# A change to a kernel

A Trainium2 kernel in Tile for eight cores. Each change is traced through the code before it is run; then its result is given, and at the end why.

## The kernel

This version passes the check below.

~~~python
from concourse import mybir
BF = mybir.dt.bfloat16
F32 = mybir.dt.float32
AF = mybir.ActivationFunctionType
ALU = mybir.AluOpType
AX = mybir.AxisListType
GROUPS = [list(range(8))]
def input_shard_spec():
    A = ("core_a", "core_b", "hbm")
    return {
        "x": (A, None, None, None),
        "L0_ffn_experts_w1": (A, None, None),
        "L0_ffn_experts_w2": (A, None, None),
        "L0_ffn_shared_w1": (A, None),
        "L0_ffn_shared_w2": (None, A),
    }
def kernel(tc, ins, outs):
    with tc.sbuf_pool(name="sb", bufs=1) as sb, tc.sbuf_pool(
        name="wk", bufs=2
    ) as wk, tc.sbuf_pool(name="fw", bufs=5) as fw, tc.psum_pool(
        name="pk", bufs=1
    ) as pk, tc.psum_pool(name="pw", bufs=6) as pw:
        body(tc, ins, outs, sb, wk, fw, pk, pw)
def body(tc, ins, outs, sb, wk, fw, pk, pw):
    nc = tc.nc
    T = 74
    NCH = 4
    NWARM = 9
    def work(shape, dt, name):
        return pw.tile(shape, dt, name=name, tag="w")
    locs = sb.tile([128, 512], BF, name="locs")
    loc = [sb.tile([128, 1024], BF, name=f"loc{c}") for c in range(NCH)]
    als = sb.tile([128, 8, 512], BF, name="als")
    al = [sb.tile([128, 8, 1024], BF, name=f"al{c}") for c in range(NCH)]
    og = [sb.tile([T, 8, 256], BF, name=f"og{p}") for p in range(2)]
    XK = [sb.tile([128, 2, 6, 96], BF, name=f"XK{p}") for p in range(2)]
    Wp = sb.tile([128, 2, 2, 1024], BF, name="Wp")
    w1 = sb.tile([128, 8, 256], BF, name="w1")
    w2 = sb.tile([128, 2, 1024], BF, name="w2")
    sw1 = sb.tile([128, 256], BF, name="sw1")
    sw2 = sb.tile([128, 2, 128], BF, name="sw2")
    wat = {n: sb.tile([128, 2, 256], BF, name="w_" + n) for n in ("Wq", "Wk", "Wv", "Wo")}
    bc2 = sb.tile([2, 256], BF, name="bc2")
    bo = sb.tile([1, 256], BF, name="bo")
    bet = sb.tile([T, 4], BF, name="bet")
    gwn = sb.tile([8, 256], BF, name="gwn")
    mzs = sb.tile([128, 2, 65], BF, name="mzs")
    MZ = sb.tile([128, 2, 130], F32, name="MZ")
    Ib = sb.tile([128, 128], BF, name="Ib")
    If = sb.tile([128, 128], F32, name="If")
    warm = sb.tile([128, 512], BF, name="warm")
    tiny = sb.tile([1, 2], F32, name="tiny")
    nc.vector.memset(warm[:].bitcast(F32), 0.0)
    nc.vector.memset(tiny[:], 0.0)
    nc.gpsimd.memset(Ib[:], 1.0)
    nc.gpsimd.affine_select(
        out=Ib[:], in_=Ib[:], pattern=[[-1, 128]], compare_op=ALU.is_equal,
        fill=0.0, base=0, channel_multiplier=1,
    )
    ind = sb.tile([2, 128], BF, name="ind")
    nc.gpsimd.memset(ind[:], 1.0)
    nc.gpsimd.affine_select(
        out=ind[:, 0:72], in_=ind[:, 0:72], pattern=[[0, 72]],
        compare_op=ALU.is_equal, fill=0.0, base=0, channel_multiplier=1,
    )
    nc.gpsimd.affine_select(
        out=ind[:, 72:128], in_=ind[:, 72:128], pattern=[[0, 56]],
        compare_op=ALU.is_equal, fill=0.0, base=-1, channel_multiplier=1,
    )
    xkf = [XK[p][32:64].rearrange("q i g w -> q (i g w)").bitcast(F32) for p in range(2)]
    nc.vector.memset(xkf[0], 0.0)
    nc.vector.memset(Wp[:, :, :, 760:1024], 0.0)
    nc.vector.memset(xkf[1], 0.0)
    nc.vector.memset(MZ[:], 0.0)
    wps_ = work([128, 512], F32, "warm_ps")
    for _ in range(NWARM):
        nc.tensor.matmul(wps_[:], warm[:, 0:128], warm[:], start=True, stop=True)
    x = ins["x"]
    def load_x(eng, b, c):
        eng.dma_start(
            out=XK[b // 2][16 * c : 16 * c + 16, b % 2],
            in_=x[b, c].rearrange("(gh i) w -> i gh w", i=16),
        )
    def load_a(eng, n):
        eng.dma_start(
            out=wat[n][:], in_=ins["L0_attn_" + n].rearrange("(m p) d -> p m d", p=128)
        )
    wps = ins["L0_tok_W"].rearrange("(m p) f -> p m f", p=128)
    nc.sync.dma_start(out=Wp[:, 0, 0, 0:768], in_=wps[:, 0])
    nc.scalar.dma_start(out=Wp[:, 1, 0, 0:768], in_=wps[:, 1])
    for c in range(3):
        load_x(nc.sync, 0, c)
        load_x(nc.scalar, 1, c)
    nc.gpsimd.dma_start(out=bc2[0:1], in_=ins["L0_tok_b"][None, :])
    nc.gpsimd.dma_start(out=bc2[1:2], in_=ins["cls_tok"][0])
    for c in range(3):
        load_x(nc.gpsimd, 2, c)
        load_x(nc.gpsimd, 3, c)
    nc.scalar.activation(tiny[:, 1:2], tiny[:, 0:1], AF.Exp)
    load_a(nc.sync, "Wq")
    load_a(nc.sync, "Wk")
    nc.sync.dma_start(out=sw1[:], in_=ins["L0_ffn_shared_w1"][:, :])
    nc.sync.dma_start(
        out=sw2[:], in_=ins["L0_ffn_shared_w2"].rearrange("(m p) h -> p m h", p=128)
    )
    w1v = ins["L0_ffn_experts_w1"][0].rearrange("(m p) d -> p m d", p=128)
    w2v = ins["L0_ffn_experts_w2"][0].rearrange("(k p) h -> p k h", p=128)
    nc.sync.dma_start(out=w1[:, 0:4], in_=w1v[:, 0:4])
    nc.sync.dma_start(out=w2[:, :, 0:512], in_=w2v[:, :, 0:512])
    load_a(nc.sync, "Wv")
    nc.sync.dma_start(out=w1[:, 4:8], in_=w1v[:, 4:8])
    nc.sync.dma_start(out=w2[:, :, 512:1024], in_=w2v[:, :, 512:1024])
    load_a(nc.sync, "Wo")
    nc.gpsimd.dma_start(
        out=mzs[:, :, 0:64], in_=ins["L0_attn_mem"].rearrange("(hp hh) d e -> (hh d) hp e", hh=2)
    )
    nc.gpsimd.dma_start(
        out=mzs[:, :, 64:65], in_=ins["L0_attn_z"].rearrange("(hp hh) d e -> (hh d) hp e", hh=2)
    )
    nc.gpsimd.dma_start(
        out=bet[:], in_=ins["L0_attn_betas"].rearrange("a h b c -> (a b c) h").to_broadcast([T, 4])
    )
    nc.gpsimd.dma_start(out=bo[:], in_=ins["L0_attn_bo"][None, :])
    nc.gpsimd.dma_start(out=gwn[:], in_=ins["L0_ffn_gate_w"][:, :])
    half = sb.tile([T, 1], F32, name="half")
    nc.vector.memset(half[:], -0.5)
    ones1 = sb.tile([1, T], BF, name="ones1")
    nc.vector.memset(ones1[:], 1.0)
    nc.scalar.copy(If[:], Ib[:])
    NEG = -1.0e30
    mk = sb.tile([T, T], BF, name="mk")
    nc.gpsimd.memset(mk[:], 0.0)
    def sel(lo, hi, step, op, base, cm, fill=NEG):
        nc.gpsimd.affine_select(
            out=mk[:, lo:hi], in_=mk[:, lo:hi], pattern=[[step, hi - lo]],
            compare_op=op, fill=fill, base=base, channel_multiplier=cm,
        )
    sel(0, 72, -1, ALU.is_ge, 0, 1)
    sel(0, 36, 0, ALU.is_ge, 35, -1)
    sel(0, 72, 0, ALU.is_ge, 71, -1)
    sel(72, 73, 0, ALU.is_ge, 35, -1)
    sel(72, 73, 0, ALU.not_equal, -72, 1, 0.0)
    sel(73, 74, 0, ALU.is_ge, -36, 1)
    sel(73, 74, 0, ALU.not_equal, -72, 1)
    iot_i = sb.tile([T, 8], mybir.dt.int32, name="iot_i")
    nc.gpsimd.iota(iot_i[:], pattern=[[1, 8]], base=0, channel_multiplier=0)
    iot = sb.tile([T, 8], F32, name="iot")
    nc.gpsimd.tensor_copy(iot[:], iot_i[:])
    g = sb.tile([T, 4], F32, name="g")
    g1 = sb.tile([T, 4], F32, name="g1")
    def prep_gates():
        eb = sb.tile([T, 4], F32, name="eb")
        nc.scalar.activation(eb[:], bet[:], AF.Exp, scale=-1.0)
        nc.vector.tensor_scalar(eb[:], eb[:], 1.0, None, ALU.add)
        nc.vector.reciprocal(g[:], eb[:])
        nc.vector.tensor_scalar(g1[:], g[:], -1.0, 1.0, ALU.mult, ALU.add)
        for hh in range(2):
            nc.vector.tensor_copy(
                MZ[64 * hh : 64 * hh + 64, :, 65 * hh : 65 * hh + 65],
                mzs[64 * hh : 64 * hh + 64],
            )
    gwT = sb.tile([128, 2, 8], F32, name="gwT")
    def prep_gw():
        gps = work([128, 2, 8], BF, "gw_ps")
        for k in range(2):
            nc.tensor.transpose(gps[:, k, :], gwn[:, k * 128 : k * 128 + 128], Ib[0:8, 0:8])
        nc.scalar.copy(gwT[:], gps[:])
    WpT = sb.tile([128, 8, 256], BF, name="WpT")
    def shift_w():
        nc.vector.tensor_copy(Wp[:, 0, 1, 0:760], Wp[:, 0, 0, 8:768])
        nc.scalar.copy(Wp[:, 1, 1, 0:760], Wp[:, 1, 0, 8:768])
    def shift_x(p):
        for i in range(2):
            nc.vector.tensor_copy(XK[p][64:112, i, :, 0:88], XK[p][0:48, i, :, 8:96])
    def prep_wp():
        for q in range(4):
            ps = work([128, 2, 256], BF, "wp_ps")
            for m in range(2):
                for j2 in range(2):
                    nc.tensor.transpose(
                        ps[:, j2, m * 128 : m * 128 + 128],
                        Wp[:, m].rearrange("p b f -> p (b f)")[:, q * 2 + j2 :: 16],
                        Ib[:],
                    )
            (nc.scalar.copy if q % 2 else nc.vector.tensor_copy)(WpT[:, 2 * q : 2 * q + 2], ps[:])
    WT = {}
    def prep_attn(n, eng):
        WT[n] = sb.tile([128, 2, 256], F32 if n in ("Wq", "Wk") else BF, name="T_" + n)
        ps = work([128, 2, 256], BF, "wa_ps")
        for k in range(2):
            for m in range(2):
                nc.tensor.transpose(
                    ps[:, k, m * 128 : m * 128 + 128], wat[n][:, m, k * 128 : k * 128 + 128], Ib[:]
                )
        eng(WT[n][:], ps[:])
    def prep_shared(eng):
        ps = work([128, 512], BF, "ws_ps")
        for k in range(2):
            nc.tensor.transpose(ps[:, k * 128 : k * 128 + 128], sw1[:, k * 128 : k * 128 + 128], Ib[:])
            nc.tensor.transpose(ps[:, 256 + k * 128 : 256 + k * 128 + 128], sw2[:, k, :], Ib[:])
        eng(locs[:], ps[:])
    def prep_chunk(c, half):
        if half == 0:
            prep_chunk.ps = work([128, 1024], BF, "wc_ps")
        ps = prep_chunk.ps
        for mm in range(2):
            m = 2 * c + mm
            for k in range(2):
                if half == 0:
                    nc.tensor.transpose(
                        ps[:, k * 256 + mm * 128 : k * 256 + mm * 128 + 128],
                        w1[:, m, k * 128 : k * 128 + 128], Ib[:],
                    )
                else:
                    nc.tensor.transpose(
                        ps[:, 512 + mm * 256 + k * 128 : 512 + mm * 256 + k * 128 + 128],
                        w2[:, k, m * 128 : m * 128 + 128], Ib[:],
                    )
        nc.scalar.copy(loc[c][:, 512 * half : 512 * half + 512], ps[:, 512 * half : 512 * half + 512])
    x2T = [sb.tile([128, 2, T], BF, name=f"x2T{p}") for p in range(2)]
    G = [sb.tile([128, 8, T], BF, name=f"G{p}") for p in range(2)]
    hps = [pk.tile([128, 404], F32, name=f"hp{p}") for p in range(2)]
    hp = [h[0:T, 0:256] for h in hps]
    yp = [h[:, 256:404].rearrange("p (k t) -> p k t", k=2) for h in hps]
    def attention(p):
        scs = []
        nc.tensor.matmul(
            hps[p][:, 0:256], ind[:], bc2[:], start=True, stop=False, skip_group_check=True
        )
        xv = XK[p][0:112].rearrange("q i g w -> q (i g w)")
        for jj in range(8):
            nc.tensor.matmul(
                hps[p][0:72, 0:256], xv[:, jj::16], WpT[0:112, jj, :],
                start=False, stop=(jj == 7), skip_group_check=True,
            )
        yield
        st = wk.tile([T, 6], F32, name="st")
        mv = wk.tile([T, 2], F32, name="mv")
        ve = wk.tile([T, 1], F32, name="ve")
        rs = wk.tile([T, 1], F32, name="rs")
        nc.vector.bn_stats(st[:], hp[p])
        yield
        nc.vector.bn_aggr(mv[:], st[:])
        nc.vector.tensor_scalar(ve[:], mv[:, 1:2], 1e-5, None, ALU.add)
        nc.gpsimd.tensor_tensor(rs[:], ve[:], half[:], ALU.pow)
        yield
        X = wk.tile([T, 256], F32, name="X")
        nc.vector.tensor_scalar(X[:], hp[p], mv[:, 0:1], rs[:], ALU.subtract, ALU.mult)
        yield
        xt = work([128, 2, T], F32, "xt_ps")
        for k in range(2):
            nc.tensor.transpose(xt[:, k, :], X[:, k * 128 : k * 128 + 128], If[0:T, 0:T])
        XTf = wk.tile([128, 2, T], F32, name="XTf")
        XTb = wk.tile([128, 2, T], BF, name="XTb")
        nc.vector.tensor_copy(XTf[:, 0], xt[:, 0])
        nc.scalar.copy(XTf[:, 1], xt[:, 1])
        nc.gpsimd.tensor_copy(XTb[:], XTf[:])
        yield
        qk = work([128, 4, T], F32, "qk_ps")
        for k in range(2):
            for a, n in enumerate(("Wq", "Wk")):
                for m in range(2):
                    nc.tensor.matmul(
                        qk[:, 2 * a + m, :], WT[n][:, k, m * 128 : m * 128 + 128], XTf[:, k, :],
                        start=(k == 0 and a == 0 and m == 0), stop=(k == 1), skip_group_check=True,
                    )
        for hh in range(2):
            sc = work([T, 2, T], F32, f"sc{hh}_ps")
            scs.append(sc)
            nc.tensor.matmul(
                sc[:], Ib[0:T, 0:T], mk[:].unsqueeze(1).to_broadcast([T, 2, T]),
                start=True, stop=False, skip_group_check=True,
            )
        yield
        qks = wk.tile([128, 4, T], F32, name="qks")
        nc.vector.tensor_copy(qks[:, 0:2], qk[:, 0:2])
        nc.scalar.copy(qks[:, 2:4], qk[:, 2:4])
        mn = wk.tile([128, 2, T], F32, name="mn")
        nc.gpsimd.tensor_scalar(mn[:], qks[:, 0:2, :], 0.0, None, ALU.min)
        mx = wk.tile([128, 2, T], F32, name="mx")
        nc.gpsimd.tensor_scalar(mx[:], qks[:, 0:2, :], 0.0, -1.0, ALU.max, ALU.add)
        yield
        for a in range(2):
            for hh in range(2):
                nc.tensor.matmul(
                    scs[hh][:, a, :], qks[64 * hh : 64 * hh + 64, a, :],
                    qks[64 * hh : 64 * hh + 64, 2 + a, :],
                    start=False, stop=(a == 1), skip_group_check=True,
                )
        vp = work([T, 4, 64], F32, "v_ps")
        for k in range(2):
            nc.tensor.matmul(vp[:], XTb[:, k, :], WT["Wv"][:, k, :], start=(k == 0), stop=(k == 1))
        th = wk.tile([128, 2, T], F32, name="th")
        nc.scalar.activation(th[:], mn[:], AF.Tanh, scale=0.5)
        e0 = wk.tile([128, 2, T], F32, name="e0")
        nc.scalar.activation(e0[:], mn[:], AF.Exp)
        nc.gpsimd.tensor_scalar(e0[:], e0[:], 1.0, 1.0, ALU.mult, ALU.add)
        yield
        nm = wk.tile([T, 4], F32, name="nm")
        sm = wk.tile([T, 4], F32, name="sm")
        P = wk.tile([T, 4, T], F32, name="P")
        for hh in range(2):
            nc.vector.tensor_reduce(
                nm[:, 2 * hh : 2 * hh + 2], scs[hh][:], AX.X, ALU.max, negate=True
            )
            for a in range(2):
                j = 2 * hh + a
                nc.scalar.activation(
                    P[:, j, :], scs[hh][:, a, :], AF.Exp,
                    bias=nm[:, j : j + 1], accum_out=sm[:, j : j + 1],
                )
        yield
        V = wk.tile([T, 4, 64], BF, name="V")
        nc.scalar.copy(V[:], vp[:])
        nt = wk.tile([128, 2, T], F32, name="nt")
        nc.vector.scalar_tensor_tensor(nt[:], th[:], 1.0, e0[:], ALU.subtract, ALU.mult)
        nc.vector.scalar_tensor_tensor(nt[:], nt[:], 4.0, e0[:], ALU.add, ALU.mult)
        sq = wk.tile([128, 2, T], F32, name="sq")
        nc.vector.scalar_tensor_tensor(sq[:], nt[:], 0.5, mx[:], ALU.mult, ALU.add)
        nd = work([T, 4, 65], F32, "nd_ps")
        for a in range(2):
            nc.tensor.matmul(
                nd[:, 2 * a : 2 * a + 2, :], sq[:, a, :], MZ[:, a, :], start=True, stop=True
            )
        yield
        rsm = wk.tile([T, 4], F32, name="rsm")
        nc.vector.reciprocal(rsm[:], sm[:])
        nc.vector.tensor_tensor(
            rsm[:].rearrange("p (hh hp) -> p hh hp", hh=2), rsm[:].rearrange("p (hh hp) -> p hh hp", hh=2),
            g1[:].rearrange("p (hp hh) -> p hh hp", hh=2), ALU.mult,
        )
        Pn = wk.tile([T, 4, T], BF, name="Pn")
        nc.vector.tensor_tensor(
            Pn[:], P[:], rsm[:].unsqueeze(2).to_broadcast([T, 4, T]), ALU.mult
        )
        yield
        pt = work([T, 4, T], BF, "pt_ps")
        for j in range(4):
            nc.tensor.transpose(pt[:, j, :], Pn[:, j, :], Ib[0:T, 0:T])
        PT = wk.tile([T, 4, T], BF, name="PT")
        nc.vector.tensor_copy(PT[:, 0:2], pt[:, 0:2])
        nc.scalar.copy(PT[:, 2:4], pt[:, 2:4])
        yield
        dn = wk.tile([T, 4], F32, name="dn")
        nc.vector.tensor_scalar(dn[:].unsqueeze(2), nd[:, :, 64:65], 1e-6, None, ALU.add)
        nc.vector.reciprocal(dn[:], dn[:])
        nc.vector.tensor_tensor(dn[:], dn[:], g[:], ALU.mult)
        A = wk.tile([T, 4, 64], BF, name="A")
        nc.vector.tensor_tensor(
            A[:], nd[:, :, 0:64], dn[:].unsqueeze(2).to_broadcast([T, 4, 64]), ALU.mult
        )
        at = work([128, 2, T], F32, "at_ps")
        for a in range(2):
            for hh in range(2):
                nc.tensor.matmul(
                    at[64 * hh : 64 * hh + 64, a, :], V[:, 2 * a + hh, :], PT[:, 2 * hh + a, :],
                    start=(a == 0), stop=False, skip_group_check=True,
                )
        yield
        for a in range(2):
            nc.tensor.matmul(
                at[:, a, :], A[:, 2 * a : 2 * a + 2, :], Ib[0:T, 0:T],
                start=False, stop=(a == 1), skip_group_check=True,
            )
        nc.tensor.matmul(hp[p], ones1[:], bo[:], start=False, stop=False, skip_group_check=True)
        oT = wk.tile([128, 2, T], BF, name="oT")
        nc.vector.tensor_copy(oT[:, 0], at[:, 0])
        nc.scalar.copy(oT[:, 1], at[:, 1])
        yield
        for k in range(2):
            nc.tensor.matmul(
                hp[p], oT[:, k, :], WT["Wo"][:, k, :], start=False, stop=(k == 1),
                skip_group_check=True,
            )
        st = wk.tile([T, 6], F32, name="st")
        mv = wk.tile([T, 2], F32, name="mv")
        ve = wk.tile([T, 1], F32, name="ve")
        rs = wk.tile([T, 1], F32, name="rs")
        nb = wk.tile([T, 1], F32, name="nb")
        nc.vector.bn_stats(st[:], hp[p])
        yield
        nc.vector.bn_aggr(mv[:], st[:])
        nc.vector.tensor_scalar(ve[:], mv[:, 1:2], 1e-5, None, ALU.add)
        nc.gpsimd.tensor_tensor(rs[:], ve[:], half[:], ALU.pow)
        yield
        X2b = wk.tile([T, 256], BF, name="X2b")
        X2 = wk.tile([T, 256], F32, name="X2")
        nc.vector.tensor_scalar(nb[:], mv[:, 0:1], rs[:], -1.0, ALU.mult, ALU.mult)
        nc.vector.tensor_scalar(X2b[:], hp[p], mv[:, 0:1], rs[:], ALU.subtract, ALU.mult)
        nc.scalar.activation(X2[:], hp[p], AF.Identity, bias=nb[:], scale=rs[:])
        x2p = work([128, 2, T], BF, "x2_ps")
        for k in range(2):
            nc.tensor.transpose(x2p[:, k, :], X2b[:, k * 128 : k * 128 + 128], Ib[0:T, 0:T])
        nc.vector.tensor_copy(x2T[p][:], x2p[:])
        yield
        x2q = work([128, 2, T], F32, "x2q_ps")
        for k in range(2):
            nc.tensor.transpose(x2q[:, k, :], X2[:, k * 128 : k * 128 + 128], If[0:T, 0:T])
        x2f = wk.tile([128, 2, T], F32, name="x2f")
        nc.vector.tensor_copy(x2f[:], x2q[:])
        yield
        lg = work([T, 8], F32, "lg_ps")
        for k in range(2):
            nc.tensor.matmul(lg[:], x2f[:, k, :], gwT[:, k, :], start=(k == 0), stop=(k == 1))
        lgs = wk.tile([T, 8], F32, name="lgs")
        nc.vector.tensor_copy(lgs[:], lg[:])
        m8 = wk.tile([T, 8], F32, name="m8")
        i8 = wk.tile([T, 8], mybir.dt.uint32, name="i8")
        pr = wk.tile([T, 4], F32, name="pr")
        i8f = wk.tile([T, 2], F32, name="i8f")
        nc.vector.max(m8[:], lgs[:])
        nc.vector.tensor_tensor(pr[:, 2:3], m8[:, 0:1], m8[:, 1:2], ALU.subtract)
        nc.scalar.activation(pr[:, 3:4], pr[:, 2:3], AF.Tanh, scale=0.5)
        nc.vector.max_index(i8[:], m8[:], lgs[:])
        nc.vector.tensor_copy(i8f[:], i8[:, 0:2])
        yield
        nc.vector.tensor_scalar(pr[:, 0:1], pr[:, 3:4], 0.5, 0.5, ALU.mult, ALU.add)
        nc.vector.tensor_scalar(pr[:, 1:2], pr[:, 3:4], -0.5, 0.5, ALU.mult, ALU.add)
        wa = wk.tile([T, 8], F32, name="wa")
        wb = wk.tile([T, 8], F32, name="wb")
        wg = wk.tile([T, 8], BF, name="wg")
        nc.vector.tensor_scalar(wa[:], iot[:], i8f[:, 0:1], pr[:, 0:1], ALU.is_equal, ALU.mult)
        nc.vector.tensor_scalar(wb[:], iot[:], i8f[:, 1:2], pr[:, 1:2], ALU.is_equal, ALU.mult)
        nc.vector.tensor_tensor(wg[:], wa[:], wb[:], ALU.add)
        yield
        for e4 in range(2):
            gp = work([128, 4, T], F32, "g_ps")
            for e in range(4):
                nc.tensor.matmul(
                    gp[:, e, :], wg[:, e4 * 4 + e : e4 * 4 + e + 1].to_broadcast([T, 128]),
                    Ib[0:T, 0:T], start=True, stop=True,
                )
            nc.scalar.copy(G[p][:, e4 * 4 : e4 * 4 + 4], gp[:])
        yield
    def unit(p, kind, i):
        tl = []
        if kind < 0:
            for r in range(4 * i, 4 * i + 4):
                tl.append(
                    (
                        [als[:, r, k * 128 : k * 128 + 128] for k in range(2)],
                        [als[:, r, 256 + k * 128 : 256 + k * 128 + 128] for k in range(2)],
                    )
                )
        else:
            a = al[kind]
            for e in (2 * i, 2 * i + 1):
                for s in range(2):
                    tl.append(
                        (
                            [a[:, e, k * 256 + s * 128 : k * 256 + s * 128 + 128] for k in range(2)],
                            [
                                a[:, e, 512 + s * 256 + k * 128 : 512 + s * 256 + k * 128 + 128]
                                for k in range(2)
                            ],
                        )
                    )
        return [p, kind, i, tl, None]
    def stage1(un):
        p, kind, i, tl, _ = un
        ps = work([128, 4, T], F32, "f_ps")
        for s in range(4):
            for k in range(2):
                nc.tensor.matmul(ps[:, s, :], tl[s][0][k], x2T[p][:, k, :], start=(k == 0), stop=(k == 1))
        h = fw.tile([128, 4, T], BF, name="hid")
        nc.scalar.activation(h[:], ps[:], AF.Silu)
        if kind >= 0:
            hg = fw.tile([128, 4, T], BF, name="hidg")
            nc.vector.tensor_tensor(
                hg[:].rearrange("p (e s) t -> p e s t", e=2),
                h[:].rearrange("p (e s) t -> p e s t", e=2),
                G[p][:, 2 * i : 2 * i + 2].unsqueeze(2).to_broadcast([128, 2, 2, T]),
                ALU.mult,
            )
            h = hg
        un[4] = h
    def stage2(un, last):
        p, kind, i, tl, h = un
        for s in range(4):
            for k in range(2):
                nc.tensor.matmul(
                    yp[p][:, k, :], tl[s][1][k], h[:, s, :],
                    start=False, stop=(last and s == 3 and k == 1), skip_group_check=True,
                )
    ob = [sb.tile([T, 256], BF, name=f"ob{p}") for p in range(2)]
    ov = outs[0].rearrange("(r p i) t d -> p i t r d", p=2, i=2)
    def finish(p, cc):
        yT = wk.tile([128, 2, T], BF, name="yT")
        nc.vector.tensor_copy(yT[:], yp[p])
        for k in range(2):
            nc.tensor.matmul(
                hps[p][0:T, k * 128 : k * 128 + 128], yT[:, k, :], Ib[:],
                start=False, stop=(k == 1), skip_group_check=True,
            )
        nc.vector.tensor_copy(ob[p][:], hp[p])
        inc = cc.remote_dma_broadcast_einops(
            og[p][:], ob[p][:], remote_sem=cc.sems[1 + NCH + p], repeat="R p f -> S p R f"
        )
        cc.wait_inc(cc.sems[1 + NCH + p], inc, acquire=[og[p][:]])
        nc.sync.dma_start(out=ov[p, 0, 1:37], in_=og[p][0:36])
        nc.scalar.dma_start(out=ov[p, 1, 1:37], in_=og[p][36:72])
        nc.sync.dma_start(out=ov[p, :, 0], in_=og[p][72:74])
    with tc.collective(
        replica_groups=GROUPS,
        shared_outs=[als[:]] + [a[:] for a in al] + [o[:] for o in og],
        sems=1 + NCH + 2,
    ) as cc:
        def send(i):
            dst, src = (als, locs) if i == 0 else (al[i - 1], loc[i - 1])
            inc = cc.remote_dma_broadcast_einops(
                dst[:], src[:], remote_sem=cc.sems[i], repeat="R p f -> S p R f"
            )
            cc.wait_inc(cc.sems[i], inc, acquire=[dst[:]])
        A = [attention(0), attention(1)]
        shift_x(0)
        shift_w()
        prep_wp()
        fill = [
            lambda: prep_attn("Wq", nc.vector.tensor_copy),
            lambda: prep_attn("Wk", nc.scalar.copy),
            lambda: shift_x(1),
            lambda: (prep_shared(nc.scalar.copy), send(0)),
            lambda: prep_chunk(0, 0),
            lambda: (prep_chunk(0, 1), send(1)),
            prep_gates,
            lambda: prep_attn("Wv", nc.scalar.copy),
            lambda: prep_chunk(1, 0),
            lambda: (prep_chunk(1, 1), send(2)),
            lambda: prep_attn("Wo", nc.scalar.copy),
            prep_gw,
            lambda: prep_chunk(2, 0),
            lambda: (prep_chunk(2, 1), send(3)),
            lambda: prep_chunk(3, 0),
            lambda: (prep_chunk(3, 1), send(4)),
        ]
        per_step = [2, 1, 2, 1, 0, 1, 1, 1, 0, 1, 0, 1, 1, 1, 1, 1, 1]
        LAG = 1
        def adv(p):
            next(A[p], None)
        fi = 0
        for step in range(24):
            adv(0)
            for _ in range(per_step[step] if step < len(per_step) else 0):
                if fi < len(fill):
                    fill[fi]()
                    fi += 1
            if step >= LAG:
                adv(1)
        order = [(-1, 0), (-1, 1)]
        units = []
        for c in range(-1, NCH):
            for p in range(2):
                for i in range(2 if c < 0 else 4):
                    units.append(unit(p, c, i))
        LA = 3
        lastof = {0: None, 1: None}
        for n, un in enumerate(units):
            lastof[un[0]] = n
        for n in range(len(units) + LA):
            if n < len(units):
                stage1(units[n])
            if n >= LA:
                m = n - LA
                stage2(units[m], lastof[units[m][0]] == m)
                if lastof[units[m][0]] == m:
                    finish(units[m][0], cc)
~~~

## The check

Each version is built for the chip and then run in the instruction-level simulator with its race detector on. The run must end, and the outputs must be finite and agree with the reference within bounds. A version can fail by a data race, a semaphore race, a deadlock, NaN or inf, wrong values, a read of memory that it has not written, or a refusal by the build. The simulator fills memory that was never written with NaN and refuses most reads of bytes that still belong to an earlier tile. Tile gives a tile its slot at its first write; tiles of one tag take their slots in the order in which the code first writes them, while other ready work may be reordered; a deadlock over slots is found when the kernel is built.

## Change 1, to the kernel above

~~~diff
--- before.py
+++ after.py
@@ -5,6 +5,11 @@
 ALU = mybir.AluOpType
 AX = mybir.AxisListType
 GROUPS = [list(range(8))]
+PLAN = (
+    "0ff" "f0" "f0" "1f" "0f" "01" "0" "1ff" "0" "1" "0f" "f1" "0" "1" "0" "10" "1f" "0"
+    "10" "1f0" "0f" "0f1" "0f1" "0f1" "0u1" "0u1" "0u1" "u1" "u1" "u1" "u1" "u1"
+    "uuvvvvvvuuuuvvvvuuuuvvvvvvvv"
+)
 def input_shard_spec():
     A = ("core_a", "core_b", "hbm")
     return {
@@ -17,7 +22,7 @@
 def kernel(tc, ins, outs):
     with tc.sbuf_pool(name="sb", bufs=1) as sb, tc.sbuf_pool(
         name="wk", bufs=2
-    ) as wk, tc.sbuf_pool(name="fw", bufs=5) as fw, tc.psum_pool(
+    ) as wk, tc.sbuf_pool(name="fw", bufs=6) as fw, tc.psum_pool(
         name="pk", bufs=1
     ) as pk, tc.psum_pool(name="pw", bufs=6) as pw:
         body(tc, ins, outs, sb, wk, fw, pk, pw)
@@ -48,6 +53,7 @@
     MZ = sb.tile([128, 2, 130], F32, name="MZ")
     Ib = sb.tile([128, 128], BF, name="Ib")
     If = sb.tile([128, 128], F32, name="If")
+    hps = [pk.tile([128, 404], F32, name=f"hp{p}") for p in range(2)]
     warm = sb.tile([128, 512], BF, name="warm")
     tiny = sb.tile([1, 2], F32, name="tiny")
     nc.vector.memset(warm[:].bitcast(F32), 0.0)
@@ -57,16 +63,6 @@
         out=Ib[:], in_=Ib[:], pattern=[[-1, 128]], compare_op=ALU.is_equal,
         fill=0.0, base=0, channel_multiplier=1,
     )
-    ind = sb.tile([2, 128], BF, name="ind")
-    nc.gpsimd.memset(ind[:], 1.0)
-    nc.gpsimd.affine_select(
-        out=ind[:, 0:72], in_=ind[:, 0:72], pattern=[[0, 72]],
-        compare_op=ALU.is_equal, fill=0.0, base=0, channel_multiplier=1,
-    )
-    nc.gpsimd.affine_select(
-        out=ind[:, 72:128], in_=ind[:, 72:128], pattern=[[0, 56]],
-        compare_op=ALU.is_equal, fill=0.0, base=-1, channel_multiplier=1,
-    )
     xkf = [XK[p][32:64].rearrange("q i g w -> q (i g w)").bitcast(F32) for p in range(2)]
     nc.vector.memset(xkf[0], 0.0)
     nc.vector.memset(Wp[:, :, :, 760:1024], 0.0)
@@ -75,6 +71,10 @@
     wps_ = work([128, 512], F32, "warm_ps")
     for _ in range(NWARM):
         nc.tensor.matmul(wps_[:], warm[:, 0:128], warm[:], start=True, stop=True)
+    for p in range(2):
+        nc.tensor.matmul(
+            hps[p][:], warm[:, 0:128], warm[:, 0:404], start=True, stop=False, skip_group_check=True
+        )
     x = ins["x"]
     def load_x(eng, b, c):
         eng.dma_start(
@@ -86,47 +86,57 @@
             out=wat[n][:], in_=ins["L0_attn_" + n].rearrange("(m p) d -> p m d", p=128)
         )
     wps = ins["L0_tok_W"].rearrange("(m p) f -> p m f", p=128)
+    w1v = ins["L0_ffn_experts_w1"][0].rearrange("(m p) d -> p m d", p=128)
+    w2v = ins["L0_ffn_experts_w2"][0].rearrange("(k p) h -> p k h", p=128)
     nc.sync.dma_start(out=Wp[:, 0, 0, 0:768], in_=wps[:, 0])
     nc.scalar.dma_start(out=Wp[:, 1, 0, 0:768], in_=wps[:, 1])
     for c in range(3):
         load_x(nc.sync, 0, c)
         load_x(nc.scalar, 1, c)
-    nc.gpsimd.dma_start(out=bc2[0:1], in_=ins["L0_tok_b"][None, :])
-    nc.gpsimd.dma_start(out=bc2[1:2], in_=ins["cls_tok"][0])
     for c in range(3):
         load_x(nc.gpsimd, 2, c)
         load_x(nc.gpsimd, 3, c)
     nc.scalar.activation(tiny[:, 1:2], tiny[:, 0:1], AF.Exp)
     load_a(nc.sync, "Wq")
     load_a(nc.sync, "Wk")
+    nc.gpsimd.dma_start(out=bc2[0:1], in_=ins["L0_tok_b"][None, :])
+    nc.gpsimd.dma_start(out=bc2[1:2], in_=ins["cls_tok"][0])
     nc.sync.dma_start(out=sw1[:], in_=ins["L0_ffn_shared_w1"][:, :])
     nc.sync.dma_start(
         out=sw2[:], in_=ins["L0_ffn_shared_w2"].rearrange("(m p) h -> p m h", p=128)
     )
-    w1v = ins["L0_ffn_experts_w1"][0].rearrange("(m p) d -> p m d", p=128)
-    w2v = ins["L0_ffn_experts_w2"][0].rearrange("(k p) h -> p k h", p=128)
     nc.sync.dma_start(out=w1[:, 0:4], in_=w1v[:, 0:4])
     nc.sync.dma_start(out=w2[:, :, 0:512], in_=w2v[:, :, 0:512])
     load_a(nc.sync, "Wv")
+    nc.sync.dma_start(
+        out=mzs[:, :, 0:64], in_=ins["L0_attn_mem"].rearrange("(hp hh) d e -> (hh d) hp e", hh=2)
+    )
+    nc.sync.dma_start(
+        out=mzs[:, :, 64:65], in_=ins["L0_attn_z"].rearrange("(hp hh) d e -> (hh d) hp e", hh=2)
+    )
+    nc.sync.dma_start(
+        out=bet[:], in_=ins["L0_attn_betas"].rearrange("a h b c -> (a b c) h").to_broadcast([T, 4])
+    )
     nc.sync.dma_start(out=w1[:, 4:8], in_=w1v[:, 4:8])
     nc.sync.dma_start(out=w2[:, :, 512:1024], in_=w2v[:, :, 512:1024])
     load_a(nc.sync, "Wo")
-    nc.gpsimd.dma_start(
-        out=mzs[:, :, 0:64], in_=ins["L0_attn_mem"].rearrange("(hp hh) d e -> (hh d) hp e", hh=2)
-    )
-    nc.gpsimd.dma_start(
-        out=mzs[:, :, 64:65], in_=ins["L0_attn_z"].rearrange("(hp hh) d e -> (hh d) hp e", hh=2)
-    )
-    nc.gpsimd.dma_start(
-        out=bet[:], in_=ins["L0_attn_betas"].rearrange("a h b c -> (a b c) h").to_broadcast([T, 4])
-    )
-    nc.gpsimd.dma_start(out=bo[:], in_=ins["L0_attn_bo"][None, :])
-    nc.gpsimd.dma_start(out=gwn[:], in_=ins["L0_ffn_gate_w"][:, :])
+    nc.sync.dma_start(out=gwn[:], in_=ins["L0_ffn_gate_w"][:, :])
+    nc.sync.dma_start(out=bo[:], in_=ins["L0_attn_bo"][None, :])
+    ind = sb.tile([2, 128], BF, name="ind")
+    nc.gpsimd.memset(ind[:], 1.0)
+    nc.gpsimd.affine_select(
+        out=ind[:, 0:72], in_=ind[:, 0:72], pattern=[[0, 72]],
+        compare_op=ALU.is_equal, fill=0.0, base=0, channel_multiplier=1,
+    )
+    nc.gpsimd.affine_select(
+        out=ind[:, 72:128], in_=ind[:, 72:128], pattern=[[0, 56]],
+        compare_op=ALU.is_equal, fill=0.0, base=-1, channel_multiplier=1,
+    )
     half = sb.tile([T, 1], F32, name="half")
     nc.vector.memset(half[:], -0.5)
     ones1 = sb.tile([1, T], BF, name="ones1")
     nc.vector.memset(ones1[:], 1.0)
-    nc.scalar.copy(If[:], Ib[:])
+    nc.gpsimd.tensor_copy(If[:], Ib[:])
     NEG = -1.0e30
     mk = sb.tile([T, T], BF, name="mk")
     nc.gpsimd.memset(mk[:], 0.0)
@@ -165,10 +175,10 @@
         for k in range(2):
             nc.tensor.transpose(gps[:, k, :], gwn[:, k * 128 : k * 128 + 128], Ib[0:8, 0:8])
         nc.scalar.copy(gwT[:], gps[:])
-    WpT = sb.tile([128, 8, 256], BF, name="WpT")
+    WpT = [sb.tile([128, 2, 256], BF, name=f"WpT{q}") for q in range(4)]
     def shift_w():
         nc.vector.tensor_copy(Wp[:, 0, 1, 0:760], Wp[:, 0, 0, 8:768])
-        nc.scalar.copy(Wp[:, 1, 1, 0:760], Wp[:, 1, 0, 8:768])
+        nc.vector.tensor_copy(Wp[:, 1, 1, 0:760], Wp[:, 1, 0, 8:768])
     def shift_x(p):
         for i in range(2):
             nc.vector.tensor_copy(XK[p][64:112, i, :, 0:88], XK[p][0:48, i, :, 8:96])
@@ -182,7 +192,7 @@
                         Wp[:, m].rearrange("p b f -> p (b f)")[:, q * 2 + j2 :: 16],
                         Ib[:],
                     )
-            (nc.scalar.copy if q % 2 else nc.vector.tensor_copy)(WpT[:, 2 * q : 2 * q + 2], ps[:])
+            (nc.scalar.copy if q % 2 else nc.vector.tensor_copy)(WpT[q][:], ps[:])
     WT = {}
     def prep_attn(n, eng):
         WT[n] = sb.tile([128, 2, 256], F32 if n in ("Wq", "Wk") else BF, name="T_" + n)
@@ -218,21 +228,18 @@
                     )
         nc.scalar.copy(loc[c][:, 512 * half : 512 * half + 512], ps[:, 512 * half : 512 * half + 512])
     x2T = [sb.tile([128, 2, T], BF, name=f"x2T{p}") for p in range(2)]
-    G = [sb.tile([128, 8, T], BF, name=f"G{p}") for p in range(2)]
-    hps = [pk.tile([128, 404], F32, name=f"hp{p}") for p in range(2)]
+    G = [[sb.tile([128, 4, T], BF, name=f"G{p}{h}") for h in range(2)] for p in range(2)]
     hp = [h[0:T, 0:256] for h in hps]
     yp = [h[:, 256:404].rearrange("p (k t) -> p k t", k=2) for h in hps]
     def attention(p):
         scs = []
-        nc.tensor.matmul(
-            hps[p][:, 0:256], ind[:], bc2[:], start=True, stop=False, skip_group_check=True
-        )
         xv = XK[p][0:112].rearrange("q i g w -> q (i g w)")
         for jj in range(8):
             nc.tensor.matmul(
-                hps[p][0:72, 0:256], xv[:, jj::16], WpT[0:112, jj, :],
-                start=False, stop=(jj == 7), skip_group_check=True,
-            )
+                hps[p][0:72, 0:256], xv[:, jj::16], WpT[jj // 2][0:112, jj % 2, :],
+                start=False, stop=False, skip_group_check=True,
+            )
+        nc.tensor.matmul(hp[p], ind[:, 0:T], bc2[:], start=False, stop=True, skip_group_check=True)
         yield
         st = wk.tile([T, 6], F32, name="st")
         mv = wk.tile([T, 2], F32, name="mv")
@@ -252,17 +259,16 @@
             nc.tensor.transpose(xt[:, k, :], X[:, k * 128 : k * 128 + 128], If[0:T, 0:T])
         XTf = wk.tile([128, 2, T], F32, name="XTf")
         XTb = wk.tile([128, 2, T], BF, name="XTb")
-        nc.vector.tensor_copy(XTf[:, 0], xt[:, 0])
-        nc.scalar.copy(XTf[:, 1], xt[:, 1])
+        nc.vector.tensor_copy(XTf[:], xt[:])
         nc.gpsimd.tensor_copy(XTb[:], XTf[:])
         yield
-        qk = work([128, 4, T], F32, "qk_ps")
-        for k in range(2):
-            for a, n in enumerate(("Wq", "Wk")):
-                for m in range(2):
+        qk = [work([128, 2, T], F32, f"{n}_ps") for n in "qk"]
+        for a, n in enumerate(("Wq", "Wk")):
+            for m in range(2):
+                for k in range(2):
                     nc.tensor.matmul(
-                        qk[:, 2 * a + m, :], WT[n][:, k, m * 128 : m * 128 + 128], XTf[:, k, :],
-                        start=(k == 0 and a == 0 and m == 0), stop=(k == 1), skip_group_check=True,
+                        qk[a][:, m, :], WT[n][:, k, m * 128 : m * 128 + 128], XTf[:, k, :],
+                        start=(k == 0), stop=(k == 1),
                     )
         for hh in range(2):
             sc = work([T, 2, T], F32, f"sc{hh}_ps")
@@ -272,19 +278,20 @@
                 start=True, stop=False, skip_group_check=True,
             )
         yield
-        qks = wk.tile([128, 4, T], F32, name="qks")
-        nc.vector.tensor_copy(qks[:, 0:2], qk[:, 0:2])
-        nc.scalar.copy(qks[:, 2:4], qk[:, 2:4])
+        qs = wk.tile([128, 2, T], F32, name="qs")
+        ks = wk.tile([128, 2, T], F32, name="ks")
+        nc.vector.tensor_copy(qs[:], qk[0][:])
+        nc.scalar.copy(ks[:], qk[1][:])
         mn = wk.tile([128, 2, T], F32, name="mn")
-        nc.gpsimd.tensor_scalar(mn[:], qks[:, 0:2, :], 0.0, None, ALU.min)
+        nc.gpsimd.tensor_scalar(mn[:], qs[:], 0.0, None, ALU.min)
         mx = wk.tile([128, 2, T], F32, name="mx")
-        nc.gpsimd.tensor_scalar(mx[:], qks[:, 0:2, :], 0.0, -1.0, ALU.max, ALU.add)
+        nc.gpsimd.tensor_scalar(mx[:], qs[:], 0.0, -1.0, ALU.max, ALU.add)
         yield
         for a in range(2):
             for hh in range(2):
                 nc.tensor.matmul(
-                    scs[hh][:, a, :], qks[64 * hh : 64 * hh + 64, a, :],
-                    qks[64 * hh : 64 * hh + 64, 2 + a, :],
+                    scs[hh][:, a, :], qs[64 * hh : 64 * hh + 64, a, :],
+                    ks[64 * hh : 64 * hh + 64, a, :],
                     start=False, stop=(a == 1), skip_group_check=True,
                 )
         vp = work([T, 4, 64], F32, "v_ps")
@@ -338,8 +345,7 @@
         for j in range(4):
             nc.tensor.transpose(pt[:, j, :], Pn[:, j, :], Ib[0:T, 0:T])
         PT = wk.tile([T, 4, T], BF, name="PT")
-        nc.vector.tensor_copy(PT[:, 0:2], pt[:, 0:2])
-        nc.scalar.copy(PT[:, 2:4], pt[:, 2:4])
+        nc.vector.tensor_copy(PT[:], pt[:])
         yield
         dn = wk.tile([T, 4], F32, name="dn")
         nc.vector.tensor_scalar(dn[:].unsqueeze(2), nd[:, :, 64:65], 1e-6, None, ALU.add)
@@ -364,8 +370,7 @@
             )
         nc.tensor.matmul(hp[p], ones1[:], bo[:], start=False, stop=False, skip_group_check=True)
         oT = wk.tile([128, 2, T], BF, name="oT")
-        nc.vector.tensor_copy(oT[:, 0], at[:, 0])
-        nc.scalar.copy(oT[:, 1], at[:, 1])
+        nc.vector.tensor_copy(oT[:], at[:])
         yield
         for k in range(2):
             nc.tensor.matmul(
@@ -402,16 +407,14 @@
         lg = work([T, 8], F32, "lg_ps")
         for k in range(2):
             nc.tensor.matmul(lg[:], x2f[:, k, :], gwT[:, k, :], start=(k == 0), stop=(k == 1))
-        lgs = wk.tile([T, 8], F32, name="lgs")
-        nc.vector.tensor_copy(lgs[:], lg[:])
         m8 = wk.tile([T, 8], F32, name="m8")
         i8 = wk.tile([T, 8], mybir.dt.uint32, name="i8")
         pr = wk.tile([T, 4], F32, name="pr")
         i8f = wk.tile([T, 2], F32, name="i8f")
-        nc.vector.max(m8[:], lgs[:])
+        nc.vector.max(m8[:], lg[:])
         nc.vector.tensor_tensor(pr[:, 2:3], m8[:, 0:1], m8[:, 1:2], ALU.subtract)
         nc.scalar.activation(pr[:, 3:4], pr[:, 2:3], AF.Tanh, scale=0.5)
-        nc.vector.max_index(i8[:], m8[:], lgs[:])
+        nc.vector.max_index(i8[:], m8[:], lg[:])
         nc.vector.tensor_copy(i8f[:], i8[:, 0:2])
         yield
         nc.vector.tensor_scalar(pr[:, 0:1], pr[:, 3:4], 0.5, 0.5, ALU.mult, ALU.add)
@@ -430,7 +433,7 @@
                     gp[:, e, :], wg[:, e4 * 4 + e : e4 * 4 + e + 1].to_broadcast([T, 128]),
                     Ib[0:T, 0:T], start=True, stop=True,
                 )
-            nc.scalar.copy(G[p][:, e4 * 4 : e4 * 4 + 4], gp[:])
+            (nc.scalar.copy if e4 else nc.vector.tensor_copy)(G[p][e4][:], gp[:])
         yield
     def unit(p, kind, i):
         tl = []
@@ -464,18 +467,21 @@
                 nc.tensor.matmul(ps[:, s, :], tl[s][0][k], x2T[p][:, k, :], start=(k == 0), stop=(k == 1))
         h = fw.tile([128, 4, T], BF, name="hid")
         nc.scalar.activation(h[:], ps[:], AF.Silu)
-        if kind >= 0:
+        un[4] = h
+    def weigh(un):
+        p, kind, i, tl, h = un[:5]
+        if kind >= 0 and len(un) == 5:
             hg = fw.tile([128, 4, T], BF, name="hidg")
             nc.vector.tensor_tensor(
                 hg[:].rearrange("p (e s) t -> p e s t", e=2),
                 h[:].rearrange("p (e s) t -> p e s t", e=2),
-                G[p][:, 2 * i : 2 * i + 2].unsqueeze(2).to_broadcast([128, 2, 2, T]),
+                G[p][i // 2][:, 2 * (i % 2) : 2 * (i % 2) + 2].unsqueeze(2).to_broadcast([128, 2, 2, T]),
                 ALU.mult,
             )
-            h = hg
-        un[4] = h
+            un[4] = hg
+            un.append(True)
     def stage2(un, last):
-        p, kind, i, tl, h = un
+        p, kind, i, tl, h = un[:5]
         for s in range(4):
             for k in range(2):
                 nc.tensor.matmul(
@@ -533,34 +539,36 @@
             lambda: prep_chunk(3, 0),
             lambda: (prep_chunk(3, 1), send(4)),
         ]
-        per_step = [2, 1, 2, 1, 0, 1, 1, 1, 0, 1, 0, 1, 1, 1, 1, 1, 1]
-        LAG = 1
-        def adv(p):
-            next(A[p], None)
+        todo = [
+            [unit(p, c, i) for c in range(-1, NCH) for i in range(2 if c < 0 else 4)]
+            for p in range(2)
+        ]
+        LA = 4
+        flight = []
+        left = [len(t) for t in todo]
+        def retire():
+            un = flight.pop(0)
+            weigh(un)
+            left[un[0]] -= 1
+            stage2(un, left[un[0]] == 0)
+            if left[un[0]] == 0:
+                finish(un[0], cc)
         fi = 0
-        for step in range(24):
-            adv(0)
-            for _ in range(per_step[step] if step < len(per_step) else 0):
-                if fi < len(fill):
-                    fill[fi]()
-                    fi += 1
-            if step >= LAG:
-                adv(1)
-        order = [(-1, 0), (-1, 1)]
-        units = []
-        for c in range(-1, NCH):
-            for p in range(2):
-                for i in range(2 if c < 0 else 4):
-                    units.append(unit(p, c, i))
-        LA = 3
-        lastof = {0: None, 1: None}
-        for n, un in enumerate(units):
-            lastof[un[0]] = n
-        for n in range(len(units) + LA):
-            if n < len(units):
-                stage1(units[n])
-            if n >= LA:
-                m = n - LA
-                stage2(units[m], lastof[units[m][0]] == m)
-                if lastof[units[m][0]] == m:
-                    finish(units[m][0], cc)
+        for tok in PLAN:
+            if tok in "01":
+                next(A[int(tok)], None)
+            elif tok == "f":
+                fill[fi]()
+                fi += 1
+            elif tok in "uv":
+                un = todo["uv".index(tok)].pop(0)
+                stage1(un)
+                flight.append(un)
+                if len(flight) > 2:
+                    weigh(flight[-3])
+                if len(flight) > LA:
+                    retire()
+        while flight:
+            retire()
+        assert fi == len(fill) and not todo[0] and not todo[1]
+        assert next(A[0], None) is None and next(A[1], None) is None
~~~

### Trace

1. The hunks in order.
- `PLAN` string added.
- `fw` goes from 5 to 6 buffers.
- `hps` tiles (pool `pk`) are created earlier.
- `ind` is built later on gpsimd.
- Two zero matmuls with `start=True` over `hps[p][:]` (128 x 404) are added.
- `bc2` loads move later; `mzs`, `bet`, `bo`, `gwn` loads move to the sync queue.
- `If` is copied by gpsimd.
- `WpT` becomes four tiles; both `shift_w` copies run on vector.
- `G` becomes two tiles per p.
- The token group drops its `start` and puts the `ind` matmul last.
- `qk` becomes two PSUM tiles of tag "w", and `qks` becomes `qs`, `ks`.
- Several half-and-half evacuations become one vector copy.
- `lgs` goes; `max` and `max_index` read `lg` in PSUM.
- `stage1` loses its gating, which moves to `weigh`.
- The schedule becomes the PLAN interpreter with `LA = 4`.

2. PLAN counts. `f`: 2, 3, 4, 5, 6 through the token "0f", 8 at "1ff", 9 at "0f", 10 at "f1", 11 at "1f", 12 at "1f0", 13 at "0f", then 14, 15, 16 at the three "0f1". `fill` has 16 entries. `u`: 3 + 5 + 2 + 4 + 4 = 18; `v`: 6 + 4 + 8 = 18. Each `todo[p]` holds 2 + 4*4 = 18. `attention` now has 21 yields, the last after the `G` copies. "0" occurs 21 times (the 18th in the last "0f1", then three "0u1"). "1" occurs 21 times (13 by the last "0f1", 16 after the "0u1" tokens, 21 after the "u1" tokens). The final `next(A[0], None) is None` would hold even for an ordinary yield, so it proves little, but the counts themselves match.

3. Are names written before use under the new order? `shift_x(1)` is the third `f`, before the first "1". Wq and Wk come before 0(6). Wv is the eighth `f`, in "1ff", before 0(7). `prep_gates` is the seventh, before 0(10) reads `MZ` and 0(11) reads `g1`. Wo is the eleventh, before 0(15). `prep_gw` is the twelfth, before 0(19). All five sends precede the first `u`. `x2T[0]` is written in 0(17) and the first `u` follows 0(19). `x2T[1]` comes in 1(17) and the first `v` after 1(21). Closed.

4. When is `G` read? `weigh(flight[-3])` first runs at the third `u`, right after 0(21), on a kind -1 unit, which does nothing. The third unit, the first with kind 0, is weighed at the fifth `u`. `G[0]` is complete. For p=1 every `v` follows 1(21). Index: unit i covers experts 2i and 2i+1. i=0 gives tile 0 columns 0:2, i=1 tile 0 columns 2:4, i=3 tile 1 columns 2:4. `len(un) == 5` turns false after `un.append(True)`, so a unit is gated once; a kind -1 unit keeps `h`. In the final drain `retire` calls `weigh` first, so the last two units are gated too.

5. Written bits in `hps`. The new matmul clears the bank's bits, writes zero and sets bits in columns 0:404 on all partitions. `warm` is zeroed by `nc.vector.memset(warm[:].bitcast(F32), 0.0)`, so no NaN enters. 404 columns times 4 bytes is 1616, one bank. Every later matmul into `hps` has `start=False`: tokens, `ind`, `bo`, Wo, `yp`, and `finish`. By the Trainium skill's PSUM page a matmul without the flag adds where the bit is set, so the first product adds to zero. Does `yp` break, having formerly overwritten clear bits? No, 0 + first product is the same. No later `start=True` falls in those two banks.

6. Token group: rows 0:72 get eight products, then `ind[:, 0:T]` (K=2, M=74) adds `bc2`. `ind` row 0 is one in columns 0:72 and row 1 in 72:128, so rows 72 and 73 get the cls token on zero. jj = 5 reads `WpT[2][0:112, 1, :]`; `prep_wp` at q=2, j2=1 wrote column set q*2+j2 = 5. Match. `ind` and `bc2` are still written earlier in the code than this read.

7. Split q/k. For m=0: k=0 start, k=1 stop; then m=1 starts in the same bank. Does that second start destroy m=0? The PSUM page states that only bits are cleared and bytes stay; m=0 is complete by then. `qs[64hh.., a]` meets `ks[64hh.., a]`, formerly columns a and 2+a. Correct.

8. Slots of tag "w", six. An attention's live tiles after each step: 6 -> 4 (q, k, sc0, sc1), 7 -> 2, 8 -> 3 with `vp`, 9 -> 1, 10 -> 1 (`nd`), 13 -> 1 (`at`), 14 -> 0; steps 5, 12 and 17 to 21 use tiles that die inside the step (step 21 makes its two in turn). Walk of the order:
- 0(6) 4, Wv fill peak 5; 0(7) 2; 0(8) 3, chunk(1,0) 4, chunk(1,1) back to 3; 1(5) peak 4.
- 0(9) leaves `vp`; 1(6) gives 5; 0(10) reads `vp` before writing `nd`, 5.
- 1(7) 3; 1(8) 4, Wo fill 5; 0(12) `pt` 5; 1(9) 2; 0(13) 2; 1(10) 2, `prep_gw` 3.
- Chunks 2 and 3 with `nd` of p=1 and `pt`: 3.

The peak is 5. Every occupant's last reader precedes the claimant whenever slots are short, so code order is a feasible execution and no slot cycle forms.

9. `fw` and `wk`. `hid`: kind -1 units hold it until `stage2`, so at the fifth `stage1` five are live, within 6. A gated unit frees `hid` at its third place. `hidg` is live for at most about three or four units, within 6. In `wk` most tags have one tile per attention against two buffers. `st`, `mv`, `ve`, `rs` have a second round at 0(15), after 1(10), when both first rounds are spent. `yT` has two tiles.

10. Space: `fw` grows by two 592-byte tiles, `lgs` goes, and `qs`/`ks` replace `qks` at equal bytes. Small growth. PSUM stays 2 + 6 = 8 banks.

11. Operand legality. `nc.vector.max(m8[:], lg[:])` has one PSUM input. `max_index` takes `m8` from SBUF and `lg` from PSUM, also one; the two-PSUM-inputs limit is not reached. `lg` lives until `max_index`, inside its step. gpsimd copies `Ib` to `If`, both SBUF. All merged copies are vector reads of PSUM into SBUF. Vector writes `G[p][0]`, scalar writes `G[p][1]`: separate tiles.

12. Sync-queue loads. Would HWDGE meet a cast? The DMA page allows casts on gpsimd only. `x` and the attention weights already go uncast into BF tiles; the dtypes of `L0_attn_mem`, `z`, `betas`, `bo`, `gate_w` are not printed. One bf16 input set fits all the printed loads, so this stays a small doubt. `bet` is a step-0 source, and a repeated source is allowed. `(hh d)` merges to one step for `mem`.

13. `todo` slices `als` and `al` before the sends. The collective already took `als[:]` before any write, and the accesses happen at `stage1` and `stage2`, after `acquire=[dst[:]]`. `finish(0)` runs once `left[0]` is 0, four `v` after the last `u`; `finish(1)` comes in the drain. Each uses its own semaphore `1 + NCH + p`, so increments do not mix.

14. Weighing: no fault was found. The riskiest new access is the accumulation into `hps` with no group start of its own; `hps[p][:], warm[:, 0:128], warm[:, 0:404], start=True` closes it by zeroing every column used. The unprinted dtypes on sync remain a residue. The forecast is a pass.

Verdict before the run: it passes the check (chance of passing: 88 in 100).

### Result

The version passed the check.

## Why change 1 passed

A near version read memory that it had not written, or went out of bounds:

~~~text
concourse.bass_interp.WorkerFailure: Worker process crashed during simulation: 2 (exit code 1), 4 (exit code 1), 5 (exit code 1), 7 (exit code 1), 8 (exit code 1)
Worker 2 raised RuntimeError: Attempt to read data for sbuf tensor x2T1_238 (id: 53) accessed memory that's uninitialized
(The other workers' errors are in this exception's `raised`, and on stderr.)
~~~

From that version to this one (the hunks that bear on the fault; 3 others are left out):

~~~diff
--- before.py
+++ after.py
@@ -8,6 +8,6 @@
 PLAN = (
     "0ff" "f0" "f0" "1f" "0f" "01" "0" "1ff" "0" "1" "0f" "f1" "0" "1" "0" "10" "1f" "0"
-    "10" "1f0" "0f" "0f1" "0f1" "0f1" "0u1" "0u1" "u01" "u01" "u1" "u1" "u1" "u1" "u1"
-    "uuuuuuuuuuuuuuuuuuuuuuuuuuuuuuu"
+    "10" "1f0" "0f" "0f1" "0f1" "0f1" "0u1" "0u1" "0u1" "u1" "u1" "u1" "u1" "u1"
+    "uuvvvvvvuuuuvvvvuuuuvvvvvvvv"
 )
 def input_shard_spec():
@@ -537,12 +540,18 @@
             lambda: (prep_chunk(3, 1), send(4)),
         ]
-        units = []
-        for c in range(-1, NCH):
-            for p in range(2):
-                for i in range(2 if c < 0 else 4):
-                    units.append(unit(p, c, i))
+        todo = [
+            [unit(p, c, i) for c in range(-1, NCH) for i in range(2 if c < 0 else 4)]
+            for p in range(2)
+        ]
         LA = 4
-        last = {un[0]: n for n, un in enumerate(units)}
-        nu = 0
+        flight = []
+        left = [len(t) for t in todo]
+        def retire():
+            un = flight.pop(0)
+            weigh(un)
+            left[un[0]] -= 1
+            stage2(un, left[un[0]] == 0)
+            if left[un[0]] == 0:
+                finish(un[0], cc)
         fi = 0
         for tok in PLAN:
@@ -552,13 +561,14 @@
                 fill[fi]()
                 fi += 1
-            elif tok == "u":
-                if nu < len(units):
-                    stage1(units[nu])
-                if nu >= LA and nu - LA < len(units):
-                    un = units[nu - LA]
-                    stage2(un, last[un[0]] == nu - LA)
-                    if last[un[0]] == nu - LA:
-                        finish(un[0], cc)
-                nu += 1
-        assert fi == len(fill) and next(A[0], None) is None and next(A[1], None) is None
-        assert nu == len(units) + LA
+            elif tok in "uv":
+                un = todo["uv".index(tok)].pop(0)
+                stage1(un)
+                flight.append(un)
+                if len(flight) > 2:
+                    weigh(flight[-3])
+                if len(flight) > LA:
+                    retire()
+        while flight:
+            retire()
+        assert fi == len(fill) and not todo[0] and not todo[1]
+        assert next(A[0], None) is None and next(A[1], None) is None
~~~

The new schedule lets expert units start while core-local attention 1 is unfinished, so the easiest break is `stage1` reading `x2T[p]` before attention p has written it. Tile orders conflicting accesses as the code issues them. A reader that the code places before the writer gets unwritten bytes.

The lines that keep it right are `un = todo["uv".index(tok)].pop(0)` and the PLAN. `u` takes only p=0 units, and the first comes after the 19th "0", while `x2T[0]` is written in the 17th. Every `v` stands after the 21st "1", while `x2T[1]` is written in the 17th.

The near version had one list, filled for each chunk with p=0 and then p=1. Its third entry, after two p=0 units of kind -1, belongs to p=1. The third `u`, at the start of the first "u01", reached it after only 15 "1" tokens, two short of the write. The message names `x2T1_238` as uninitialized, which fits; the message gives no instruction, but in the printed code only the `stage1` matmuls read `x2T[p]`.

The rule comes from the message and the code's own order. `hps` also holds: the zero matmul over 404 columns sets the bits that all later `start=False` products add to, as the PSUM page states.

The trace in hindsight. Step 3 decided it, with "the first `u` follows 0(19)" and "the first `v` after 1(21)"; step 2's counts support it and recount to 16 `f`, 18 `u`, 18 `v`, 21 of each digit and 21 yields. Step 8 has a slip: it counts step 20 of `attention` among those that use a tag "w" tile; it uses none, and the peak is unchanged. The slot walk of step 8 recounts to a peak of 5 of 6, and step 9 to five live `hid`.

Step 14 ranked the `hps` accumulation as riskiest; the near run shows the `x2T` order was the place that really broke, though step 3 had closed it. Step 12 rested on input dtypes that are not printed, and the pass settles that doubt about the sync queue for the build and simulator. Chip behaviour: not run.

To carry over. When a kernel's issue order is moved into a token string, count for each consumer token which work item it pops and how many producer tokens stand before it. A list shared by two streams can pop the unfinished stream's item first.
